# A change to a kernel

A Trainium2 kernel in raw Bass for eight cores. Each change is traced through the code before it is run; then its result is given, and at the end why.

## The inputs

From the reference program:

~~~python
kernel_name = 'mk_seq_preln_d1_jaxref_1024_e7882f'
def setup_inputs(seed: int = 0):
    np.random.seed(seed)
    _w = jnp.asarray
    def _L0_attn_setup():
        import jax, jax.numpy as jnp
        import numpy as np
        import math
        EMBED_DIM = 1024
        NUM_HEADS = 16
        NUM_KV_HEADS = 16
        DEPTH = 12
        HEAD_DIM = EMBED_DIM // NUM_HEADS // 2
        LAMBDA_INIT = 0.8 - 0.6 * math.exp(-0.3 * DEPTH)
        EPS = 1e-05
        THETA = 0.0001
        def rope(q):
            b, s, h, d = q.shape
            pos = jnp.arange(s, dtype=jnp.float32)[:, None]
            freq = 1.0 / THETA ** (2.0 * jnp.arange(d // 2, dtype=jnp.float32) / d)
            ang = pos * freq
            cos = jnp.cos(ang)[None, :, None, :].astype(q.dtype)
            sin = jnp.sin(ang)[None, :, None, :].astype(q.dtype)
            qr = q.reshape(b, s, h, d // 2, 2)
            q0, q1 = (qr[..., 0], qr[..., 1])
            out = jnp.stack([q0 * cos - q1 * sin, q0 * sin + q1 * cos], axis=-1)
            return out.reshape(q.shape)
        key = jax.random.key(seed)
        ks = jax.random.split(key, 10)
        d = EMBED_DIM
        sd = 1.0 / math.sqrt(d)
        return {'x': jax.random.normal(ks[0], (1, 2048, d), dtype=jnp.float32), 'Wq': jax.random.normal(ks[1], (d, d), dtype=jnp.float32) * sd, 'Wk': jax.random.normal(ks[2], (d, d), dtype=jnp.float32) * sd, 'Wv': jax.random.normal(ks[3], (d, d), dtype=jnp.float32) * sd, 'Wo': jax.random.normal(ks[4], (d, d), dtype=jnp.float32) * sd, 'lambda_q1': jax.random.normal(ks[5], (HEAD_DIM,), dtype=jnp.float32) * 0.1, 'lambda_k1': jax.random.normal(ks[6], (HEAD_DIM,), dtype=jnp.float32) * 0.1, 'lambda_q2': jax.random.normal(ks[7], (HEAD_DIM,), dtype=jnp.float32) * 0.1, 'lambda_k2': jax.random.normal(ks[8], (HEAD_DIM,), dtype=jnp.float32) * 0.1, 'subln_g': jnp.ones((2 * HEAD_DIM,), dtype=jnp.float32)}
    _L0_attn_in = _L0_attn_setup()
    def _L0_ffn_setup():
        import jax, jax.numpy as jnp
        import numpy as np
        B, S, D, E = (4, 4096, 1024, 8)
        key = jax.random.key(seed)
        ks = jax.random.split(key, 6)
        scale = 1.0 / np.sqrt(D)
        return {'tokens': jax.random.normal(ks[0], (B, S, D), dtype=jnp.float32), 'gate_w': jax.random.normal(ks[1], (D, E), dtype=jnp.float32) * scale, 'w0': jax.random.normal(ks[2], (D, D), dtype=jnp.float32) * scale, 'b0': jax.random.normal(ks[3], (D,), dtype=jnp.float32) * 0.01, 'w1': jax.random.normal(ks[4], (D, D), dtype=jnp.float32) * scale, 'b1': jax.random.normal(ks[5], (D,), dtype=jnp.float32) * 0.01}
    _L0_ffn_in = _L0_ffn_setup()
    _d = {
        "L0_attn_x": _L0_attn_in["x"],
        "L0_attn_Wq": _L0_attn_in["Wq"],
        "L0_attn_Wk": _L0_attn_in["Wk"],
        "L0_attn_Wv": _L0_attn_in["Wv"],
        "L0_attn_Wo": _L0_attn_in["Wo"],
        "L0_attn_lambda_q1": _L0_attn_in["lambda_q1"],
        "L0_attn_lambda_k1": _L0_attn_in["lambda_k1"],
        "L0_attn_lambda_q2": _L0_attn_in["lambda_q2"],
        "L0_attn_lambda_k2": _L0_attn_in["lambda_k2"],
        "L0_attn_subln_g": _L0_attn_in["subln_g"],
        "L0_ffn_gate_w": _L0_ffn_in["gate_w"],
        "L0_ffn_w0": _L0_ffn_in["w0"],
        "L0_ffn_b0": _L0_ffn_in["b0"],
        "L0_ffn_w1": _L0_ffn_in["w1"],
        "L0_ffn_b1": _L0_ffn_in["b1"],
    }
    _x0 = _d["L0_attn_x"]
    _d["L0_attn_x"] = jax.random.normal(jax.random.fold_in(jax.random.key(seed), 1), (4, 4096, 1024), dtype=_x0.dtype)
    del _x0
    return _d
~~~

## The kernel

This version passes the check below. Parts that the changes do not touch are left out, as marked.

~~~python
import numpy as np
import ml_dtypes
import concourse.bass as bass
import concourse.mybir as mybir
from concourse.bass_utils import run_bass_kernel_spmd
from contextlib import ExitStack
F32 = mybir.dt.float32
BF16 = mybir.dt.bfloat16
I32 = mybir.dt.int32
AF = mybir.ActivationFunctionType
ALU = mybir.AluOpType
AX = mybir.AxisListType
B, S, D = 4, 4096, 1024
QT = 2048
NT = 32
NCH = 8
LAMBDA_INIT = 0.8 - 0.6 * float(np.exp(-3.6))
EPS = 1e-5
SCALE = float(1.0 / np.sqrt(32.0))
NU = 32
US = 2 * NT
NTL = NU * US
RING = 12
GROUP = 4
XB = 8
BURSTS = (2, 4, 7)
CUTS = (0, 3, 6, NCH)
NORM_STEP = 25
ROOT_STEP = 20
ROOT_BITS = float(0x5F3759DF)
class Count:
    def __init__(self):
        self.n = 0
    def up(self, by=1):
        self.n += by
        return self.n
def unit_order():
    order = [(p, qc) for p in range(4) for qc in range(3)]
    order += [(p, qc) for qc in range(2) for p in (4, 5)]
    order += [(p, qc) for qc in range(2) for p in (6, 7)]
    order += [(p, 2) for p in range(4, 8)]
    order += [(p, 3) for p in range(8)]
    return order
ORDER = unit_order()
FRESH = [u == 0 or ORDER[u][0] != ORDER[u - 1][0] for u in range(32)]
TAIL_AT = (19 * 8, 19 * 8 + 34, 19 * 8 + 68)
CHUNK_AT = {19: 0, 23: 1, 27: 2}
def unit(u):
    return ORDER[u]
def load_number(u):
    return sum(FRESH[:u + 1]) - 1
def last_unit(n):
    return max(u for u in range(NU) if load_number(u) == n)
def key_seq(u, m):
    return 2 * load_number(u) + m
def key_end(ks):
    return (2 * last_unit(ks // 2) + ks % 2 + 1) * NT
def value_seq(u):
    return load_number(u)
def value_end(vs):
    return (2 * last_unit(vs) + 2) * NT
def chunk_stored(qc, b, u):
    return 16 * sum(1 for v in range(u + 1) if ORDER[v][1] == qc and v % 2 == b)
def norm_of(u):
    if u < 15 and u % 5 in (1, 2, 3):
        return (u // 5 + 1, u % 5 - 1)
    return None
def side_of(u, k):
    g = 8 * u + k
# ... lines 70 to 79 left out
    return ()
def burst_of(u, ls):
    slot, r = ls // 8, ls % 8
    places = (3, 4, 7) if slot == 3 and norm_of(u) else BURSTS
    return (slot, places.index(r)) if u < NU and r in places else (None, None)
def tail_slot(u, k):
    for c in range(3):
        if 0 <= 8 * u + k - TAIL_AT[c] < 34:
            return c, 8 * u + k - TAIL_AT[c]
    return None, None
def tail_of(c, s):
    if s < 8:
# ... lines 92 to 101 left out
    return ()
def part_of(u, ls):
    slot, b = burst_of(u, ls)
    labels = side_of(u, slot) if slot is not None else ()
    if len(labels) == 1:
        return labels[0], CUTS[b], CUTS[b + 1]
    if len(labels) == 2:
        c, s = tail_slot(u, slot)
        n = 3 * (s - 9) + b
        if n < 16:
# ... lines 112 to 114 left out
            return ("g", c, t), 4 * n - 8, 4 * n - 4
    return None, 0, 0
def value_order():
    values, sums, k, g = [], [], 0, 0
    for i in range(NTL + US):
        u, ls = i // US, i % US
        busy = part_of(u, ls)[0]
        due, group = [], None
        if not busy and g < NTL // GROUP and i >= GROUP * g + GROUP + 1:
            group = g
# ... lines 125 to 134 left out
def last_labels():
    order = []
    for t in range(4):
        order += [("e", 3, 0, t, 0), ("e", 3, 0, t, 1)]
        if t < 3:
            order.append(("g", 3, t))
        if t == 2:
            order.append(("g", 3, 3))
    return order + [("e", 3, 1, t, h) for t in range(4) for h in range(2)]
LAST = last_labels()
LAST_OUT = [("wo", 3, t, h) for t in range(4) for h in range(2)]
def use_numbers():
    use, rot = {}, {}
    def add(label):
        use[label] = len(use)
        if label[0] in "kq" and label[-1] == 1:
            rot[label[:3]] = len(rot)
# ... lines 152 to 167 left out
    first = len(use)
    for u in range(NU + 1):
        for ls in range(US):
            if ls == NORM_STEP and norm_of(u):
                add(("n",) + norm_of(u))
            label, lo, hi = part_of(u, ls)
            if label and lo == 0:
                add(label)
# ... lines 176 to 179 left out
USE, ROT, FIRST_MAIN, FIRST_END = use_numbers()
VALUES, SUMS = value_order()
def stored_all(kind, q, b):
    return 32 * sum(1 for k, r in ROT.items() if k[:2] == (kind, q) and r % 2 == b)
def square_set(q, ev):
    if q == 0:
        return ((0, None), (0, ("n", 0, 0)), (1, None))[ev]
    return ((0, ("n", 0, 1) if q == 1 else ("n", q - 1, 2)),
            (1, ("n", 0, 2) if q == 1 else ("n", q - 1, 1)),
            (0, ("n", q, 0)))[ev]
def build_program():
    nc = bass.Bass("TRN2", target_bir_lowering=False)
    def din(name, shape, dt=F32):
        return nc.dram_tensor(name, shape, dt, kind="ExternalInput").ap()
    def dint(name, shape, dt=BF16):
        return nc.dram_tensor(name, shape, dt, kind="Internal").ap()
# ... lines 196 to 205 left out
    gvec_d = din("gvec", [128, 1])
    lamv_d = din("lamv", [1, 128])
    cos_d = din("cosT", [128, S], BF16)
    sin_d = din("sinT", [128, S], BF16)
    identb_d = din("identb", [128, 128], BF16)
    identf_d = din("identf", [128, 128])
    ones32_d = din("ones32", [128, 32], BF16)
    blk8_d = din("blk8", [128, 32], BF16)
    out_d = nc.dram_tensor("out", [QT, D], F32, kind="ExternalOutput").ap()
    K_s = dint("K_s", [4, 2, 128, S])
    Q_s = dint("Q_s", [4, 2, 128, QT])
    V_s = dint("V_s", [8, 128, NT * 128])
    M_s = dint("M_s", [4, 8, 512])
    attn_s = dint("attn_s", [D, QT])
    st = ExitStack()
    def sem(name):
        return st.enter_context(nc.semaphore(name))
    def sb(scope, name, shape, dt):
        return scope.enter_context(nc.sbuf_tensor(name, shape, dt))
    def ps(scope, name, shape, dt):
        return scope.enter_context(nc.psum_tensor(name, shape, dt))
    s_cst = sem("s_cst")
    s_idb = sem("s_idb")
    s_lam = sem("s_lam")
    s_tab = [sem(f"s_tab{i}") for i in range(4)]
    s_wk = sem("s_wk")
    s_wq = sem("s_wq")
    s_wv = sem("s_wv")
    s_xld = [sem(f"s_xld{i}") for i in range(XB)]
    s_var = sem("s_var")
    s_lnl = sem("s_lnl")
    s_rstd = sem("s_rstd")
    s_nmr = sem("s_nmr")
    s_h = sem("s_h")
    s_tr = sem("s_tr")
    s_ht = sem("s_ht")
    s_pu = sem("s_pu")
    s_pe = sem("s_pe")
    s_re = sem("s_re")
    s_rt = sem("s_rt")
    s_sqt = sem("s_sqt")
    s_sqv = sem("s_sqv")
    s_kst = [[sem(f"s_kst{q}_{b}") for b in range(2)] for q in range(4)]
    s_qst = [[sem(f"s_qst{q}_{b}") for b in range(2)] for q in range(4)]
    s_vst = [[sem(f"s_vst{q}_{b}") for b in range(2)] for q in range(4)]
    s_mp = sem("s_mp")
    s_ml = sem("s_ml")
    s_ms = sem("s_ms")
    s_mr = sem("s_mr")
    s_mst = sem("s_mst")
    s_kz = sem("s_kz")
    s_kld = [sem(f"s_kld{i}") for i in range(3)]
    s_qld = [sem(f"s_qld{i}") for i in range(3)]
    s_vld = [sem(f"s_vld{i}") for i in range(2)]
    s_smm = sem("s_smm")
    s_se = sem("s_se")
    s_satt = sem("s_satt")
    s_zb = sem("s_zb")
    s_xy = sem("s_xy")
    s_zf = sem("s_zf")
    s_can = sem("s_can")
    s_ast = [[sem(f"s_ast{i}_{b}") for b in range(2)] for i in range(4)]
    s_w2 = sem("s_w2")
    s_atl = sem("s_atl")
    s_x1l = [sem(f"s_x1l{i}") for i in range(4)]
    s_r2 = sem("s_r2")
    s_h2 = sem("s_h2")
    s_h2t = sem("s_h2t")
    s_g1 = sem("s_g1")
    s_g2 = sem("s_g2")
    s_ge = sem("s_ge")
    s_sil = sem("s_sil")
    s_y = sem("s_y")
    s_tt = sem("s_tt")
    s_te = sem("s_te")
    s_fin = [sem(f"s_fin{i}") for i in range(4)]
    s_out = [sem(f"s_out{i}") for i in range(4)]
    s_dv = sem("s_dv")
    identb = sb(st, "identb_s", [128, 128], BF16)
    identf = sb(st, "identf_s", [128, 128], F32)
    ones32 = sb(st, "ones32_s", [128, 32], BF16)
    blk8 = sb(st, "blk8_s", [128, 32], BF16)
    ones8 = sb(st, "ones8", [8, 512], BF16)
    gvec = sb(st, "gvec_s", [128, 1], F32)
    gg = sb(st, "gg_s", [128, 1], F32)
    lamv = sb(st, "lamv_s", [128, 128], F32)
    lamp = sb(st, "lamp", [128, 64], F32)
    lamr = sb(st, "lamr", [128, 8], F32)
    lamneg = sb(st, "lamneg", [128, 1], F32)
    mx = sb(st, "mx", [32, 16], F32)
    red = sb(st, "red", [128, 1], F32)
    mv = sb(st, "mv", [128, 16], F32)
    bst = sb(st, "bst", [128, 24], F32)
    rst = sb(st, "rst", [128, 16], F32)
    rsp = sb(st, "rsp", [128, 32], F32)
    Kb = [sb(st, f"Kb{i}", [128, S], BF16) for i in range(3)]
    xvs = ExitStack()
    xb = [sb(xvs, f"xb{i}", [128, D], F32) for i in range(4)]
    xvs.close()
    Vb = [sb(st, f"Vb{i}", [128, NT * 128], BF16) for i in range(2)]
    Qb = [[sb(st, f"Qb{i}_{m}", [128, 512], BF16) for m in range(2)] for i in range(3)]
    xs = sb(st, "xs", [128, 512], F32)
    asum = sb(st, "asum", [128, 512], F32)
    zt = sb(st, "zt", [128, 512], F32)
    zp = sb(st, "zp", [128, 16], F32)
    zr = sb(st, "zr", [64, 16], F32)
    zq = sb(st, "zq", [128, 16], F32)
    zm = sb(st, "zm", [128, 16], F32)
    zl = sb(st, "zl", [128, 16], F32)
    zi = sb(st, "zi", [128, 16], F32)
    zrep = zt
    hbs = ExitStack()
    hb = [sb(hbs, f"hb{i}", [128, D], BF16) for i in range(2)]
    hbs.close()
    t1 = [sb(st, f"t1_{i}", [128, 512], F32) for i in range(2)]
    anbuf = [sb(st, f"anbuf{i}", [128, 512], BF16) for i in range(2)]
    pts = ExitStack()
    pt = sb(pts, "pt", [128, RING * 1024], BF16)
    pts.close()
    xbs = ExitStack()
    xb += [sb(xbs, f"xb{i}", [128, D], F32) for i in range(4, XB)]
    xbs.close()
    hold = ExitStack()
    sb(hold, "ring_space", [128, RING * 1024], BF16)
    p1 = ExitStack()
    hT = sb(p1, "hT", [128, NCH * S], BF16)
    cosT = sb(p1, "cos_s", [128, S], BF16)
    sinT = sb(p1, "sin_s", [128, S], BF16)
    wk = sb(p1, "wk_s", [128, NCH * 256], BF16)
    wq = sb(p1, "wq_s", [128, NCH * 256], BF16)
    wv = sb(p1, "wv_s", [128, NCH * 256], BF16)
    tec = sb(p1, "tec", [128, 512], F32)
    tes = sb(p1, "tes", [128, 512], F32)
    tos = sb(p1, "tos", [128, 512], F32)
# ... lines 340 to 380 left out
    PRO_BANKS = (psP, psX, psY, psZ, pr[0], pr[1])
    OUT_BANKS = (psX, psY, psZ, psP, pn[0], pn[1], pn[2], pn[3])
    END_BANKS = (psZ, psP, pn[0], pn[1], pn[2], pn[3])
    def bank_of(label):
        k = USE[label]
        if k < FIRST_MAIN:
            return PRO_BANKS[k % 6]
        if k < FIRST_END:
            return psP
        if label in LAST_OUT:
            return OUT_BANKS[LAST_OUT.index(label)]
        return END_BANKS[LAST.index(label) % 6]
    def taken_before(label):
        k = USE[label]
        if k < FIRST_MAIN:
            return max(k - 5, 0)
        if k < FIRST_END:
            return k
        n = LAST.index(label)
        return USE[LAST_OUT[2 + n] if n < 6 else LAST[n - 6]] + 1
    def tanh_of(c, e, t):
        return h2[t % 2] if c < 3 or t < 2 else h2f[t % 2]
    hT_v = hT.rearrange("p (c t) -> p c t", c=NCH)
    attn_v = attn_s.rearrange("(g p) t -> p g t", p=128)
    def sync_program(sp):
        def load_tile(t):
            if t >= XB:
                sp.wait_ge(s_h, t - XB + 1)
            sp.dma_start(out=xb[t % XB][:, :], in_=x_d[t * 128:(t + 1) * 128, :]
                         ).then_inc(s_xld[t % XB], 16)
# ... lines 411 to 442 left out
        def load_values(u):
            vs, p = value_seq(u), unit(u)[0]
            for i in range(2):
                sp.wait_ge(s_vst[p // 2][i], 128)
            if vs >= 2:
                sp.wait_ge(s_satt, value_end(vs - 2))
            sp.dma_start(out=Vb[vs % 2][:, :], in_=V_s[p, :, :]).then_inc(s_vld[vs % 2], 16)
# ... lines 450 to 465 left out
        def load_shifts(u):
            p = unit(u)[0]
            q, b = p // 2, u % 3
            sp.wait_ge(s_mst, 16 * (q + 1))
            for m in range(2):
                for hd in range(2):
                    m8 = 4 * (p % 2) + 2 * hd + m
                    sp.dma_start(out=Qb[b][m][64 * hd + 32:64 * hd + 33, :],
                                 in_=M_s[q, m8:m8 + 1, :]).then_inc(s_qld[b], 16)
        def load_chunk(c):
            n = NCH if c < 3 else NCH - 1
            for b in range(2):
                sp.wait_ge(s_ast[c][b], chunk_stored(c, b, NU - 1 if c < 3 else NU - 2))
            if c == 0:
                sp.wait_ge(s_w2, 16)
# ... lines 481 to 484 left out
            for t in range(4):
# ... lines 486 to 488 left out
                sp.dma_start(out=x1[t][:, :], in_=x_d[r:r + 128, :]).then_inc(s_x1l[t], 16)
        for u in range(NU):
            new = FRESH[u]
            if new:
# ... lines 493 to 510 left out
    def tensor_program(te):
        te.wait_ge(s_idb, 16)
        def open_use(label):
            if taken_before(label) > 0:
                te.wait_ge(s_pe, taken_before(label))
            return bank_of(label)
# ... lines 517 to 538 left out
        def norms(q, ev):
            bank = open_use(("n", q, ev))
            sq = (sqA, sqB)[square_set(q, ev)[0]]
            c0 = 4 if ev == 1 else 0
            te.wait_ge(s_sqv, ROT[("q", q, 3) if ev == 2 else ("k", q, c0 + 3)] + 1)
            for j in range(4):
                mm = te.matmul(bank[32 * j:32 * j + 32, :], blk8[:, :], sq[j][:, :],
                               start=True, stop=True, tile_position=(0, 32 * j),
                               skip_group_check=True)
            mm.then_inc(s_pu, 1)
# ... lines 549 to 624 left out
        def out_proj(label, lo, hi):
            _, c, t, h = label
            bank = open_use(label) if lo == 0 else bank_of(label)
            if lo == 0:
                te.wait_ge(s_w2, 16 * 6)
                te.wait_ge(s_atl, 16 * (c + 1))
            for cc in range(lo, hi):
                mm = te.matmul(bank[:, :], attT[:, cc * 512 + t * 128:cc * 512 + t * 128 + 128],
                               wo[:, cc * D + h * 512:cc * D + h * 512 + 512],
                               start=(cc == 0), stop=(cc == NCH - 1), skip_group_check=True)
            if hi == NCH:
                mm.then_inc(s_pu, 1)
        def turn_h2(label, lo, hi):
            _, c, t, a = label
            bank = open_use(label) if lo == 0 else bank_of(label)
            if lo == 0:
                te.wait_ge(s_h2, 4 * c + t + 1)
            for j in range(lo // 2, hi // 2):
                f = (4 * a + j) * 128
                mm = te.transpose(bank[:, j * 128:j * 128 + 128], h2[t % 2][:, f:f + 128], identf[:, :])
            if hi == NCH:
                mm.then_inc(s_pu, 1)
# ... lines 647 to 659 left out
        def expert(label, lo, hi):
            _, c, e, t, h = label
            bank = open_use(label) if lo == 0 else bank_of(label)
            if lo == 0:
                te.wait_ge(s_h2t, 8 * c + 2 * t + 2)
            for cc in range(lo, hi):
                mm = te.matmul(bank[:, :], h2T[t][:, cc * 128:cc * 128 + 128],
                               wT[e][:, cc * D + h * 512:cc * D + h * 512 + 512],
                               start=(cc == 0), stop=(cc == NCH - 1), skip_group_check=True)
            if hi == NCH:
                mm.then_inc(s_pu, 1)
        def side(label, lo, hi):
            kind = label[0]
            if kind in "kqv":
                project(label, lo, hi)
            elif kind == "wo":
                out_proj(label, lo, hi)
            elif kind == "t":
                turn_h2(label, lo, hi)
            elif kind == "g":
                gate(label, lo, hi)
            else:
                expert(label, lo, hi)
        for i in range(NTL + US):
            u, ls = i // US, i % US
            if i < NTL:
                score_tile(i)
            if SUMS[i] is not None:
                sum_tiles(SUMS[i])
            for k in VALUES[i]:
                value_tile(k)
            if u < NU and ls == NORM_STEP and norm_of(u):
                norms(norm_of(u)[0], norm_of(u)[1])
            label, lo, hi = part_of(u, ls)
            if label:
                side(label, lo, hi)
        def last_proj(t, h, lo, hi):
            bank = bank_of(("wo", 3, t, h))
            for cc in range(lo, hi):
                mm = te.matmul(bank[:, :], attT[:, cc * 512 + t * 128:cc * 512 + t * 128 + 128],
                               wo[:, cc * D + h * 512:cc * D + h * 512 + 512],
                               start=(cc == 0), stop=(cc == NCH - 1), skip_group_check=True)
            return mm
# ... lines 703 to 719 left out
        last_proj(1, 1, 0, NCH - 1)
        te.wait_ge(s_zf, 2 * NU)
        last_proj(1, 0, 0, NCH - 1)
        te.wait_ge(s_xy, 2 * NU)
        last_proj(0, 0, 0, NCH - 1)
        last_proj(0, 1, 0, NCH - 1)
        te.wait_ge(s_can, NU)
        for t in range(4):
            for h in range(2):
# ... lines 729 to 735 left out
    def vector_program(ve):
        dv = Count()
        def step(inst):
            inst.then_inc(s_dv, 1)
            ve.wait_ge(s_dv, dv.up())
        def inverse_root(y, x, a):
            step(ve.tensor_scalar(y.bitcast(I32), x.bitcast(I32), -0.5, ROOT_BITS, op0=ALU.mult,
                                  op1=ALU.add))
            for _ in range(3):
                step(ve.scalar_tensor_tensor(a, y, -0.5, y, op0=ALU.mult, op1=ALU.mult))
                step(ve.tensor_tensor(a, a, x, op=ALU.mult))
                step(ve.scalar_tensor_tensor(y, a, 1.5, y, op0=ALU.add, op1=ALU.mult))
        ve.memset(ones8[:, :], 1.0)
        def lambda_products():
            ve.wait_ge(s_cst, 80)
            ve.tensor_scalar(gg[:, :], gvec[:, :], float(1.0 - LAMBDA_INIT), None, op0=ALU.mult)
            ve.tensor_tensor(lamp[:, 0:32], lamv[:, 0:32], lamv[:, 32:64], op=ALU.mult)
            step(ve.tensor_tensor(lamp[:, 32:64], lamv[:, 64:96], lamv[:, 96:128], op=ALU.mult))
            ve.reduce_sum(lamr[:, 0:1], lamp[:, 0:32], axis=AX.X)
            ve.reduce_sum(lamr[:, 1:2], lamp[:, 32:64], axis=AX.X).then_inc(s_lam, 1)
        def lambda_weight():
            ve.wait_ge(s_lam, 2)
            step(ve.tensor_tensor(lamr[:, 4:5], lamr[:, 2:3], lamr[:, 3:4], op=ALU.subtract))
            step(ve.tensor_scalar(lamneg[:, :], lamr[:, 4:5], float(LAMBDA_INIT), -1.0, op0=ALU.add,
                                  op1=ALU.mult))
        def stats(t):
            a, o = t % XB, 2 * (t % XB)
            b0 = 12 * (t % 2)
            ve.wait_ge(s_xld[a], 16 * (t // XB + 1))
            ve.bn_stats(bst[:, b0:b0 + 6], xb[a][:, 0:512])
            step(ve.bn_stats(bst[:, b0 + 6:b0 + 12], xb[a][:, 512:1024]))
            step(ve.bn_aggr(mv[:, o:o + 2], bst[:, b0:b0 + 12]))
            ve.tensor_scalar(rsp[:, a:a + 1], mv[:, o + 1:o + 2], float(EPS), None, op0=ALU.add
                             ).then_inc(s_var, 1)
        def shift(t):
            a, o = t % XB, 2 * (t % XB)
            ve.wait_ge(s_rstd, t + 1)
            ve.tensor_scalar(rsp[:, 16 + a:17 + a], mv[:, o:o + 1], rsp[:, 8 + a:9 + a], -1.0,
                             op0=ALU.mult, op1=ALU.mult).then_inc(s_nmr, 1)
        def rotate(label):
# ... lines 776 to 790 left out
        def keep_values(label):
            _, q, vt = label
            ve.wait_ge(s_pu, USE[label] + 1)
            if vt >= 2:
                ve.wait_ge(s_vst[q][vt % 2], 16 * (vt // 2))
            elif q >= 1:
                ve.wait_ge(s_vst[q - 1][vt % 2], 128)
            ve.tensor_copy(vst[vt % 2][:, :], bank_of(label)[:, :]).then_inc(s_pe, 1)
        def largest(q, ev):
            label = ("n", q, ev)
            ve.wait_ge(s_pu, USE[label] + 1)
            ve.reduce_max(red[:, :], bank_of(label)[:, :], axis=AX.X).then_inc(s_pe, 1)
            ve.wait_ge(s_pe, USE[label] + 1)
            for j in range(4):
                i = ve.tensor_copy(mx[:, 4 * ev + j:4 * ev + j + 1], red[32 * j:32 * j + 32, :])
            step(i)
        def shift_product():
            ve.reduce_max(mx[:, 12:13], mx[:, 0:8], axis=AX.X)
            step(ve.reduce_max(mx[:, 13:14], mx[:, 8:12], axis=AX.X))
            ve.tensor_tensor(mx[:, 14:15], mx[:, 12:13], mx[:, 13:14], op=ALU.mult).then_inc(s_mp, 1)
        def shift_row(q):
            ve.wait_ge(s_ms, q + 1)
            if q >= 1:
                ve.wait_ge(s_mst, 16 * q)
            ve.tensor_scalar(mrow[:, :], ones8[:, :], mx[0:8, 15:16], -1.0, op0=ALU.mult,
                             op1=ALU.mult).then_inc(s_mr, 1)
        for t in range(3):
            stats(t)
        shift(0)
        for t in range(NT + 5):
            if t + 1 < NT:
                shift(t + 1)
            if t + 3 < NT:
                stats(t + 3)
            if t == 3:
                lambda_products()
            if t == 6:
                lambda_weight()
            c, part = (t - 1) // 4 - 1, (t - 1) % 4
            if c < 0:
                continue
            if part == 0:
                rotate(("k", 0, c, 0))
                rotate(("k", 0, c, 1))
            elif part == 1 and c < 4:
                rotate(("q", 0, c, 0))
                rotate(("q", 0, c, 1))
            elif part >= 2:
                keep_values(("v", 0, 2 * c + part - 2))
            if c == 4 and part == 1:
                largest(0, 0)
                largest(0, 2)
        largest(0, 1)
        shift_product()
        shift_row(0)
        def take_sums(n):
            if n % 2 == 0 and n >= 2:
                ve.wait_ge(s_can, n // 2)
            ve.wait_ge(s_zb, (n + 1) * NT // GROUP)
            ve.transpose(zt[:, :], psZ[:, :]).then_inc(s_zf, 1)
            ve.wait_ge(s_zf, n + 1)
        def take_values(n):
            ve.wait_ge(s_satt, (n + 1) * NT)
            step(ve.tensor_copy(xs[:, :], psX[:, :]))
            ve.tensor_tensor(asum[:, :], xs[:, :], psY[:, :], op=ALU.add).then_inc(s_xy, 1)
        def invert():
            zt3 = zt.rearrange("p (b r) -> p b r", r=32)
            step(ve.tensor_tensor(zr[0:64, :], zt3[0:64, :, 0], zt3[64:128, :, 0], op=ALU.add))
            step(ve.reciprocal(zr[0:64, :], zr[0:64, :]))
            for part in range(4):
                h0 = 32 * (part // 2)
                i = ve.tensor_copy(zq[32 * part:32 * part + 32, :], zr[h0:h0 + 32, :])
            step(i)
        def spread(small):
            step(ve.transpose(zrep.rearrange("p (b r) -> p b r", r=32)[:, :, :],
                              small[:, :].unsqueeze(2).to_broadcast([128, 16, 32])))
        def first_map(u):
            ve.wait_ge(s_xy, 2 * u + 1)
            step(ve.tensor_tensor(t1[u % 2][:, :], asum[:, :], zrep[:, :], op=ALU.mult))
        def second_map(u):
            ve.wait_ge(s_xy, 2 * u + 2)
            step(ve.tensor_tensor(xs[:, :], asum[:, :], zrep[:, :], op=ALU.mult))
            step(ve.scalar_tensor_tensor(t1[u % 2][:, :], xs[:, :], lamneg[:, 0:1], t1[u % 2][:, :],
                                         op0=ALU.mult, op1=ALU.add))
        def turn_squares(u):
            step(ve.tensor_tensor(xs[:, :], t1[u % 2][:, :], t1[u % 2][:, :], op=ALU.mult))
            step(ve.transpose(zt[:, :], xs[:, :]))
        def mean_square():
            step(ve.reduce_sum(zp[:, :], zt.rearrange("p (b r) -> p b r", r=32)[:, :, :], axis=AX.X))
            for g in range(4):
                h0 = 64 * (g // 2)
                step(ve.tensor_tensor(zm[32 * g:32 * g + 32, :], zp[h0:h0 + 32, :],
                                      zp[h0 + 32:h0 + 64, :], op=ALU.add))
            step(ve.tensor_scalar(zm[:, :], zm[:, :], 1.0 / 64, float(EPS), op0=ALU.mult, op1=ALU.add))
        def finish_unit(u):
            spread(zi)
            if u >= 2:
                p, qc = unit(u - 2)
                ve.wait_ge(s_ast[qc][u % 2], chunk_stored(qc, u % 2, u - 2))
            dst = anbuf[u % 2][:, :]
            if u == NU - 1:
                ve.wait_ge(s_pu, USE[("wo", 2, 3, 1)] + 1)
                dst = attT[:, (NCH - 1) * 512:NCH * 512]
            ve.scalar_tensor_tensor(dst, t1[u % 2][:, :], gg[:, 0:1], zrep[:, :],
                                    op0=ALU.mult, op1=ALU.mult).then_inc(s_can, 1)
        def add_residual(label):
            _, c, t, h = label
            ve.wait_ge(s_pu, USE[label] + 1)
            ve.wait_ge(s_x1l[t], 16 * (c + 1))
            ve.tensor_tensor(x1[t][:, h * 512:h * 512 + 512], bank_of(label)[:, :],
                             x1[t][:, h * 512:h * 512 + 512], op=ALU.add).then_inc(s_pe, 1)
        def keep_turned(label):
            _, c, t, a = label
            ve.wait_ge(s_pu, USE[label] + 1)
            if 4 * c + t >= 2:
                ve.wait_ge(s_h2t, 2 * (4 * c + t - 2) + a + 1)
            ve.tensor_copy(h2f[t % 2][:, a * 512:a * 512 + 512], bank_of(label)[:, :]
                           ).then_inc(s_pe, 1)
        def keep_logits(label):
            _, c, t = label
            ve.wait_ge(s_pu, USE[label] + 1)
            ve.tensor_copy(lg[:, 8 * t:8 * t + 8], bank_of(label)[:, 0:8]).then_inc(s_pe, 1)
        def keep_expert(label):
            _, c, e, t, h = label
            ve.wait_ge(s_pu, USE[label] + 1)
            if e == 0 and c >= 1 and h == 0:
                ve.wait_ge(s_out[t], 16 * c)
            if e == 1:
                ve.wait_ge(s_y, 8 * c + t + 1)
            ve.tensor_tensor(zb[t][:, h * 512:h * 512 + 512], bank_of(label)[:, :],
                             bbc[e][:, h * 512:h * 512 + 512], op=ALU.add).then_inc(s_pe, 1)
        def take(label):
            kind = label[0]
            if kind in "kq":
                rotate(label)
            elif kind == "v":
                keep_values(label)
            elif kind == "wo":
                add_residual(label)
            elif kind == "t":
                keep_turned(label)
            elif kind == "g":
                keep_logits(label)
            else:
                keep_expert(label)
        def stats2(c, t):
            ve.wait_ge(s_pe, USE[("wo", c, t, 1)] + 1)
            ve.bn_stats(bst[:, 0:6], x1[t][:, 0:512])
            step(ve.bn_stats(bst[:, 6:12], x1[t][:, 512:1024]))
            step(ve.bn_aggr(mv[:, 2 * t:2 * t + 2], bst[:, 0:12]))
            if t == 3:
                step(ve.tensor_scalar(rst[:, 0:4], mv[:, 0:8].rearrange("p (t k) -> p t k", k=2)[:, :, 1],
                                      float(EPS), None, op0=ALU.add))
                inverse_root(rst[:, 4:8], rst[:, 0:4], rst[:, 8:12])
        def normalize2(c, t):
            if 4 * c + t >= 2:
                ct = (c, t - 2) if t >= 2 else (c - 1, t + 2)
                ve.wait_ge(s_pu, USE[("t", ct[0], ct[1], 1)] + 1)
            ve.tensor_scalar(h2[t % 2][:, :], x1[t][:, :], mv[:, 2 * t:2 * t + 1], rst[:, 4 + t:5 + t],
                             op0=ALU.subtract, op1=ALU.mult).then_inc(s_h2, 1)
        def first_choice(c):
# ... lines 952 to 967 left out
        def gate_factors(c):
            ve.wait_ge(s_ge, 2 * c + 2)
            step(ve.reduce_sum(gs[:, 20:24], lgd.rearrange("p (t e) -> p t e", e=8)[:, :, :], axis=AX.X))
            step(ve.reciprocal(gs[:, 24:28], gs[:, 20:24]))
            ve.scalar_tensor_tensor(gs[:, 32:36], gs[:, 4:8], 0.5, gs[:, 24:28], op0=ALU.mult,
                                    op1=ALU.mult)
            step(ve.tensor_tensor(gs[:, 28:32], gs[:, 12:16], gs[:, 40:44], op=ALU.mult))
            step(ve.scalar_tensor_tensor(gs[:, 36:40], gs[:, 28:32], 0.5, gs[:, 24:28], op0=ALU.mult,
                                         op1=ALU.mult))
        def mix(c, e, t):
            ve.wait_ge(s_sil, 8 * c + 4 * e + t + 1)
            step(ve.scalar_tensor_tensor(zb[t][:, :], tanh_of(c, e, t)[:, :], 1.0, zb[t][:, :],
                                         op0=ALU.add, op1=ALU.mult))
        def add_expert(c, e, t):
            dst = (x1[t], zb[t])[e]
            ve.scalar_tensor_tensor(dst[:, :], zb[t][:, :], gs[:, 32 + 4 * e + t:33 + 4 * e + t],
                                    x1[t][:, :], op0=ALU.mult, op1=ALU.add).then_inc(s_y, 1)
        def after(c, s):
            if s < 8 and s % 2 == 1:
                stats2(c, s // 2)
            if s == 8:
                normalize2(c, 0)
                normalize2(c, 1)
            if s in (9, 11):
                normalize2(c, (s - 5) // 2)
            if s == 15:
                first_choice(c)
            if s in (17, 19, 21, 23):
                mix(c, 0, (s - 17) // 2)
            if s == 18:
                gate_factors(c)
                add_expert(c, 0, 0)
            if s in (19, 21, 23):
                add_expert(c, 0, (s - 17) // 2)
            if s in (26, 28, 30, 32):
                mix(c, 1, (s - 26) // 2)
                add_expert(c, 1, (s - 26) // 2)
        for i in range(NTL + US):
            u, ls = i // US, i % US
            if ls == 1 and u >= 1:
                take_sums(2 * u - 1)
            if ls == 33 and u < NU:
                take_sums(2 * u)
            if ls == 3 and u >= 1:
                take_values(2 * u - 1)
            if ls == 35 and u < NU:
                take_values(2 * u)
            label, lo, hi = part_of(u, ls)
            if label and hi == NCH:
                take(label)
            slot, b = burst_of(u, ls)
            if b == 2 and tail_slot(u, slot)[0] is not None:
                after(*tail_slot(u, slot))
            if (ls == 8 and u >= 1) or (ls == 40 and u < NU):
                invert()
                spread(zq)
            if ls == 8 and u >= 1:
                second_map(u - 1)
            if ls == 16 and u >= 1:
                turn_squares(u - 1)
                mean_square()
            if ls == ROOT_STEP and u >= 1:
                inverse_root(zi[:, :], zm[:, :], zl[:, :])
            if ls == 40 and u < NU:
                first_map(u)
            if u < NU and ls == NORM_STEP and norm_of(u):
                largest(norm_of(u)[0], norm_of(u)[1])
                if norm_of(u)[1] == 2:
                    shift_product()
            if ls == 28 and u >= 1:
                finish_unit(u - 1)
            if ls == 31 and u < NU and norm_of(u) and norm_of(u)[1] == 2:
                shift_row(norm_of(u)[0])
        def stats_last(t):
            ve.wait_ge(s_pe, USE[("wo", 3, t, 1)] + 1)
            ve.bn_stats(bst[:, 0:6], x1[t][:, 0:512])
            step(ve.bn_stats(bst[:, 6:12], x1[t][:, 512:1024]))
            step(ve.bn_aggr(mv[:, 2 * t:2 * t + 2], bst[:, 0:12]))
            step(ve.tensor_scalar(rst[:, t:t + 1], mv[:, 2 * t + 1:2 * t + 2], float(EPS), None,
                                  op0=ALU.add))
            inverse_root(rst[:, 4 + t:5 + t], rst[:, t:t + 1], rst[:, 8 + t:9 + t])
            ve.tensor_scalar(rst[:, 12 + t:13 + t], mv[:, 2 * t:2 * t + 1], rst[:, 4 + t:5 + t], -1.0,
                             op0=ALU.mult, op1=ALU.mult).then_inc(s_r2, 1)
        def add_half(t, h):
            ve.wait_ge(s_sil, 28 + 2 * t + h + 1)
            f = slice(h * 512, h * 512 + 512)
            step(ve.scalar_tensor_tensor(zb[t][:, f], tanh_of(3, 1, t)[:, f], 1.0, zb[t][:, f],
                                         op0=ALU.add, op1=ALU.mult))
            ve.scalar_tensor_tensor(zb[t][:, f], zb[t][:, f], gs[:, 36 + t:37 + t], x1[t][:, f],
                                    op0=ALU.mult, op1=ALU.add).then_inc(s_y, 1)
        for t in range(4):
            take(("wo", 3, t, 0))
            take(("wo", 3, t, 1))
            stats_last(t)
        for label in LAST:
            take(label)
            if label == ("g", 3, 3):
                first_choice(3)
            if label == ("e", 3, 0, 3, 1):
                gate_factors(3)
                for t in range(2):
                    mix(3, 0, t)
                    add_expert(3, 0, t)
            if label[0] == "e" and label[2] == 1:
                t, h = label[3], label[4]
                if h == 0 and t >= 1:
                    add_half(t - 1, 1)
                if h == 1:
                    if t < 2:
                        mix(3, 0, t + 2)
                        add_expert(3, 0, t + 2)
                    add_half(t, 0)
        add_half(3, 1)
    def scalar_program(sc):
        def lambda_exps():
            sc.wait_ge(s_lam, 1)
            sc.activation(lamr[:, 2:3], lamr[:, 0:1], AF.Exp)
            sc.activation(lamr[:, 3:4], lamr[:, 1:2], AF.Exp).then_inc(s_lam, 1)
        def rstd(t):
            a = t % XB
            sc.wait_ge(s_var, t + 1)
            sc.activation(rsp[:, 24 + a:25 + a], rsp[:, a:a + 1], AF.Ln).then_inc(s_lnl, 1)
            sc.wait_ge(s_lnl, t + 1)
            sc.activation(rsp[:, 8 + a:9 + a], rsp[:, 24 + a:25 + a], AF.Exp, scale=-0.5
                          ).then_inc(s_rstd, 1)
        def normalize(t):
            a, b = t % XB, t % 2
            sc.wait_ge(s_nmr, t + 1)
            if t >= 2:
                sc.wait_ge(s_tr, t - 1)
            sc.activation(hb[b][:, :], xb[a][:, :], AF.Identity, bias=rsp[:, 16 + a:17 + a],
                          scale=rsp[:, 8 + a:9 + a]).then_inc(s_h, 1)
        def keep_turned(t):
            sc.wait_ge(s_tr, t + 1)
            sc.copy(hT_v[:, :, t * 128:(t + 1) * 128],
                    trb[t % 2].rearrange("p (c f) -> p c f", c=NCH)[:, :, :]).then_inc(s_ht, 1)
        rstd(0)
        rstd(1)
        for t in range(NT):
            normalize(t)
            if t >= 1:
                keep_turned(t - 1)
            if t + 2 < NT:
                rstd(t + 2)
            if t == 5:
                lambda_exps()
        keep_turned(NT - 1)
        def shift_root(q):
            sc.wait_ge(s_mp, q + 1)
            sc.activation(mx[:, 14:15], mx[:, 14:15], AF.Ln).then_inc(s_ml, 1)
            sc.wait_ge(s_ml, q + 1)
            sc.activation(mx[:, 15:16], mx[:, 14:15], AF.Exp, scale=0.5).then_inc(s_ms, 1)
        def gate_exp(c):
            sc.wait_ge(s_g1, c + 1)
            sc.activation(lgd[:, :], lgd[:, :], AF.Exp).then_inc(s_ge, 1)
            sc.wait_ge(s_g2, c + 1)
            sc.activation(gs[:, 40:44], gs[:, 16:20], AF.Exp).then_inc(s_ge, 1)
        def tanh_half(c, e, t):
            sc.wait_ge(s_pe, USE[("e", c, e, t, 1)] + 1)
            if c == 3:
                sc.wait_ge(s_h2t, 32)
            elif e == 0 and t < 2:
                sc.wait_ge(s_pu, USE[("t", c, t + 2, 1)] + 1)
            else:
                sc.wait_ge(s_y, 8 * c + 4 * e + t - 1)
            sc.activation(tanh_of(c, e, t)[:, :], zb[t][:, :], AF.Tanh, scale=0.5).then_inc(s_sil, 1)
        def between(c, s):
            if s == 16:
                gate_exp(c)
            if s in (17, 19, 21, 23):
                tanh_half(c, 0, (s - 17) // 2)
            if s in (26, 28, 30, 32):
                tanh_half(c, 1, (s - 26) // 2)
        shift_root(0)
        sc.wait_ge(s_pe, FIRST_MAIN)
        for i in range(NTL + US):
            u, ls = i // US, i % US
            p, r = i % 2, i % RING
            if i < NTL:
                sc.wait_ge(s_smm, i + 1)
                if i >= RING and (i - RING) % GROUP == 0:
                    sc.wait_ge(s_zb, (i - RING) // GROUP + 1)
                    sc.wait_ge(s_satt, i - RING + GROUP)
                sc.activation(pt[:, r * 1024:r * 1024 + 1024], psS[:, p * 1024:p * 1024 + 1024],
                              AF.Exp, scale=SCALE).then_inc(s_se, 1)
            if ls == 29 and u < NU and norm_of(u) and norm_of(u)[1] == 2:
                shift_root(norm_of(u)[0])
            slot, b = burst_of(u, ls)
            if b == 1 and tail_slot(u, slot)[0] is not None:
                between(*tail_slot(u, slot))
        def normalize_last(t):
            sc.wait_ge(s_r2, t + 1)
            if t < 2:
                sc.wait_ge(s_y, 20 + t + 3)
            else:
                sc.wait_ge(s_tt, 2 * (t - 2) + 2)
            sc.activation(h2[t % 2][:, :], x1[t][:, :], AF.Identity, bias=rst[:, 12 + t:13 + t],
                          scale=rst[:, 4 + t:5 + t]).then_inc(s_h2, 1)
        def keep_last(t):
            for a, bank in ((0, psX), (1, psY)):
                sc.wait_ge(s_tt, 2 * t + a + 1)
                sc.wait_ge(s_h2t, 2 * (12 + t - 2) + a + 1)
                sc.copy(h2f[t % 2][:, a * 512:a * 512 + 512], bank[:, :]).then_inc(s_te, 1)
        def tanh_last(t, h):
            f = slice(h * 512, h * 512 + 512)
            sc.wait_ge(s_pe, USE[("e", 3, 1, t, h)] + 1)
            sc.wait_ge(s_y, (25, 26, 27, 30)[t])
            sc.activation(tanh_of(3, 1, t)[:, f], zb[t][:, f], AF.Tanh, scale=0.5).then_inc(s_sil, 1)
        for t in range(4):
            normalize_last(t)
            keep_last(t)
        gate_exp(3)
        for t in range(4):
            tanh_half(3, 0, t)
        for t in range(4):
            for h in range(2):
                tanh_last(t, h)
    def gpsimd_program(gp):
        def load_weight(kind, q):
            dst, src, done = {"k": (wk, wk_d, s_wk), "q": (wq, wq_d, s_wq), "v": (wv, wv_d, s_wv)}[kind]
            if q >= 1:
                last = {"k": ("k", q - 1, 7, 1), "q": ("q", q - 1, 3, 1), "v": ("v", q - 1, 15)}
                gp.wait_ge(s_pu, USE[last[kind]] + 1)
            gp.dma_start(out=dst.rearrange("p (c f) -> p c f", c=NCH)[:, :, :],
                         in_=src.rearrange("(c p) f -> p c f", p=128)[:, :, q * 256:q * 256 + 256]
                         ).then_inc(done, 16)
        for kind in "kqv":
            load_weight(kind, 0)
        for b in range(3):
            gp.memset(Kb[b][:, :], 1.0)
            for m in range(2):
                i = gp.memset(Qb[b][m][:, :], 0.0)
        i.then_inc(s_kz, 1)
        stored = [None, None]
        def rotate(kind, q, c):
            r = ROT[(kind, q, c)]
            b = r % 2
            done = (s_kst if kind == "k" else s_qst)[q][b]
            gp.wait_ge(s_pe, USE[(kind, q, c, 1)] + 1)
            if stored[b] is not None:
                gp.wait_ge(stored[b][0], stored[b][1])
            gp.tensor_tensor(Est[b][:, :], tec[:, :], tos[:, :], op=ALU.subtract).then_inc(s_re, 1)
            gp.tensor_tensor(Ost[b][:, :], tes[:, :], toc[:, :], op=ALU.add).then_inc(s_rt, 1)
            gp.wait_ge(s_re, r + 1)
            gp.wait_ge(s_rt, r + 1)
            dram = K_s if kind == "k" else Q_s
            for e, src in ((0, Est[b]), (1, Ost[b])):
                gp.dma_start(out=dram[q, e, :, c * 512:c * 512 + 512], in_=src[:, :]
                             ).then_inc(done, 16)
            n = stored[b][1] if stored[b] is not None and stored[b][0] is done else 0
            stored[b] = (done, n + 32)
            ev = 2 if kind == "q" else c // 4
            if c % 4 == 0 and square_set(q, ev)[1]:
                gp.wait_ge(s_pu, USE[square_set(q, ev)[1]] + 1)
            sq = (sqA, sqB)[square_set(q, ev)[0]][c % 4]
            gp.tensor_tensor(sqe[:, :], Est[b][:, :], Est[b][:, :], op=ALU.mult)
            gp.tensor_tensor(sqo[:, :], Ost[b][:, :], Ost[b][:, :], op=ALU.mult).then_inc(s_sqt, 1)
            gp.wait_ge(s_sqt, r + 1)
            gp.tensor_tensor(sq[:, :], sqe[:, :], sqo[:, :], op=ALU.add).then_inc(s_sqv, 1)
            gp.wait_ge(s_sqv, r + 1)
        def store_values(q, vt):
            b = vt % 2
            gp.wait_ge(s_pe, USE[("v", q, vt)] + 1)
            gp.dma_start(out=V_s.rearrange("r p f -> p r f")[:, 2 * q:2 * q + 2, vt * 256:vt * 256 + 256],
                         in_=vst[b].rearrange("p (r f) -> p r f", r=2)[:, :, :]
                         ).then_inc(s_vst[q][b], 16)
        def store_row(q):
            gp.wait_ge(s_mr, q + 1)
            gp.dma_start(out=M_s[q, :, :], in_=mrow[:, :]).then_inc(s_mst, 16)
        for c in range(NCH):
            rotate("k", 0, c)
            if c < 4:
# ... lines 1240 to 1245 left out
        def store_unit(u):
            p, qc = unit(u)
            gp.wait_ge(s_can, u + 1)
            gp.dma_start(out=attn_s[p * 128:(p + 1) * 128, qc * 512:qc * 512 + 512],
                         in_=anbuf[u % 2][:, :]).then_inc(s_ast[qc][u % 2], 16)
# ... lines 1251 to 1264 left out
        def cast_turned(c, t, a):
            if c < 3:
                gp.wait_ge(s_pe, USE[("t", c, t, a)] + 1)
            else:
                gp.wait_ge(s_te, 2 * t + a + 1)
            if c >= 1 and a == 0:
                gp.wait_ge(s_pu, USE[("e", c - 1, 1, t, 1)] + 1)
            gp.tensor_copy(h2T[t][:, a * 512:a * 512 + 512], h2f[t % 2][:, a * 512:a * 512 + 512]
                           ).then_inc(s_h2t, 1)
        def store_out(c, t):
            r = c * 512 + t * 128
            gp.wait_ge(s_y, 8 * c + 4 + t + 1)
            gp.dma_start(out=out_d[r:r + 128, :], in_=zb[t][:, :]).then_inc(s_out[t], 16)
        for u in range(NU + 1):
            for slot in range(8):
                for label in side_of(u, slot) if u < NU else ():
                    if label[0] in "kq" and label[3] == 1:
                        rotate(label[0], label[1], label[2])
                    if label[0] == "v":
                        store_values(label[1], label[2])
                    if label[0] == "t":
                        cast_turned(label[1], label[2], label[3])
                if slot == 3 and 1 <= u < NU:
                    store_unit(u - 1)
                if slot == 4 and u < NU and norm_of(u) and norm_of(u)[1] == 2:
                    store_row(norm_of(u)[0])
                c, s = tail_slot(u, slot)
# ... lines 1292 to 1303 left out
        def _(sync):
            sync_program(sync)
        @block.tensor
        def _(tensor):
            tensor_program(tensor)
        @block.vector
        def _(vector):
            vector_program(vector)
        @block.scalar
        def _(scalar):
            scalar_program(scalar)
        @block.gpsimd
        def _(gpsimd):
            gpsimd_program(gpsimd)
    st.close()
    return nc
def _rope_tables():
    d = 32
    e = (2.0 * np.arange(d // 2, dtype=np.float32) / np.float32(d)).astype(np.float32)
    freq = (np.float32(1.0) / (np.float32(0.0001) ** e)).astype(np.float32)
    pos = np.arange(S, dtype=np.float32)[:, None]
    ang = (pos * freq[None, :]).astype(np.float32)
    return np.cos(ang).astype(np.float32), np.sin(ang).astype(np.float32)
def _quads(w):
    v = w.reshape(D, 4, 8, 16, 2).transpose(0, 1, 4, 2, 3)
    return np.ascontiguousarray(v.reshape(D, D))
_NC_CACHE = {}
def kernel(L0_attn_x, L0_attn_Wq, L0_attn_Wk, L0_attn_Wv, L0_attn_Wo,
           L0_attn_lambda_q1, L0_attn_lambda_k1, L0_attn_lambda_q2, L0_attn_lambda_k2,
           L0_attn_subln_g, L0_ffn_gate_w, L0_ffn_w0, L0_ffn_b0, L0_ffn_w1, L0_ffn_b1):
    def f32(a):
        return np.ascontiguousarray(np.asarray(a, dtype=np.float32))
# ... lines 1336 to 1340 left out
    shared = {
# ... lines 1342 to 1345 left out
        "gvec": np.tile(f32(L0_attn_subln_g), 2).reshape(128, 1), "lamv": lamv,
        "identb": ident.astype(ml_dtypes.bfloat16), "identf": ident,
        "ones32": np.ones((128, 32), dtype=np.float32).astype(ml_dtypes.bfloat16),
        "blk8": np.tile(np.kron(np.eye(8, dtype=np.float32), np.ones((16, 1), dtype=np.float32)),
# ... lines 1350 to 1355 left out
    for core in range(8):
# ... lines 1357 to 1361 left out
        m["cosT"] = np.ascontiguousarray(np.tile(cosT[order].T, (8, 1))).astype(ml_dtypes.bfloat16)
        m["sinT"] = np.ascontiguousarray(np.tile(sinT[order].T, (8, 1))).astype(ml_dtypes.bfloat16)
# ... lines 1364 to 1366 left out
    for core in range(8):
# ... lines 1368 to 1371 left out
~~~

## The check

Each version is built for the chip and then run in the instruction-level simulator with its race detector on. The run must end, and the outputs must be finite and agree with the reference within bounds. A version can fail by a data race, a semaphore race, a deadlock, NaN or inf, wrong values, a read of memory that it has not written, or a refusal by the build. The simulator fills memory that was never written with NaN and refuses most reads of bytes that still belong to an earlier tile. The race detector takes semaphore waits and drains, with what follows from them, as order. Queue order serves between TensorE's matmuls and transposes, except in the row-tile case below; on another engine it does not order a compute instruction's write after an earlier compute instruction's read, whatever the distance. It also counts as data races, when nothing orders them, two engines on one PSUM bank and 32-partition quadrant, reads included; two matmuls from different row tiles of one tiling mode into one bank and quadrant; and two Pool instructions in which different Q7 cores both read or both write the same 16 partitions, the cores being counted from each operand's start partition. A wait on an engine's compute instruction covers its earlier compute instructions. Most reads of SBUF or PSUM bytes last written under another tensor's name are refused, padding included.

## Change 1, to the kernel above

~~~diff
--- before.py
+++ after.py
@@ -263,11 +263,16 @@
     s_zb = sem("s_zb")
     s_xy = sem("s_xy")
     s_zf = sem("s_zf")
+    s_cu = sem("s_cu")
+    s_cl = sem("s_cl")
+    s_cr = sem("s_cr")
     s_can = sem("s_can")
     s_ast = [[sem(f"s_ast{i}_{b}") for b in range(2)] for i in range(4)]
     s_w2 = sem("s_w2")
     s_atl = sem("s_atl")
     s_x1l = [sem(f"s_x1l{i}") for i in range(4)]
+    s_v2 = sem("s_v2")
+    s_l2 = sem("s_l2")
     s_r2 = sem("s_r2")
     s_h2 = sem("s_h2")
     s_h2t = sem("s_h2t")
@@ -276,6 +281,7 @@
     s_ge = sem("s_ge")
     s_sil = sem("s_sil")
     s_y = sem("s_y")
+    s_nm = sem("s_nm")
     s_tt = sem("s_tt")
     s_te = sem("s_te")
     s_fin = [sem(f"s_fin{i}") for i in range(4)]
@@ -875,14 +881,20 @@
         def turn_squares(u):
             step(ve.tensor_tensor(xs[:, :], t1[u % 2][:, :], t1[u % 2][:, :], op=ALU.mult))
             step(ve.transpose(zt[:, :], xs[:, :]))
-        def mean_square():
+        def mean_square(u):
             step(ve.reduce_sum(zp[:, :], zt.rearrange("p (b r) -> p b r", r=32)[:, :, :], axis=AX.X))
             for g in range(4):
                 h0 = 64 * (g // 2)
                 step(ve.tensor_tensor(zm[32 * g:32 * g + 32, :], zp[h0:h0 + 32, :],
                                       zp[h0 + 32:h0 + 64, :], op=ALU.add))
-            step(ve.tensor_scalar(zm[:, :], zm[:, :], 1.0 / 64, float(EPS), op0=ALU.mult, op1=ALU.add))
+            i = ve.tensor_scalar(zm[:, :], zm[:, :], 1.0 / 64, float(EPS), op0=ALU.mult, op1=ALU.add)
+            if u < NU - 1:
+                step(i)
+            else:
+                i.then_inc(s_cu, 1)
         def finish_unit(u):
+            if u == NU - 1:
+                ve.wait_ge(s_cr, 1)
             spread(zi)
             if u >= 2:
                 p, qc = unit(u - 2)
@@ -1025,8 +1037,8 @@
                 second_map(u - 1)
             if ls == 16 and u >= 1:
                 turn_squares(u - 1)
-                mean_square()
-            if ls == ROOT_STEP and u >= 1:
+                mean_square(u - 1)
+            if ls == ROOT_STEP and 1 <= u < NU:
                 inverse_root(zi[:, :], zm[:, :], zl[:, :])
             if ls == 40 and u < NU:
                 first_map(u)
@@ -1043,11 +1055,8 @@
             ve.bn_stats(bst[:, 0:6], x1[t][:, 0:512])
             step(ve.bn_stats(bst[:, 6:12], x1[t][:, 512:1024]))
             step(ve.bn_aggr(mv[:, 2 * t:2 * t + 2], bst[:, 0:12]))
-            step(ve.tensor_scalar(rst[:, t:t + 1], mv[:, 2 * t + 1:2 * t + 2], float(EPS), None,
-                                  op0=ALU.add))
-            inverse_root(rst[:, 4 + t:5 + t], rst[:, t:t + 1], rst[:, 8 + t:9 + t])
-            ve.tensor_scalar(rst[:, 12 + t:13 + t], mv[:, 2 * t:2 * t + 1], rst[:, 4 + t:5 + t], -1.0,
-                             op0=ALU.mult, op1=ALU.mult).then_inc(s_r2, 1)
+            ve.tensor_scalar(rst[:, t:t + 1], mv[:, 2 * t + 1:2 * t + 2], float(EPS), None, op0=ALU.add
+                             ).then_inc(s_v2, 1)
         def add_half(t, h):
             ve.wait_ge(s_sil, 28 + 2 * t + h + 1)
             f = slice(h * 512, h * 512 + 512)
@@ -1117,6 +1126,12 @@
             sc.activation(mx[:, 14:15], mx[:, 14:15], AF.Ln).then_inc(s_ml, 1)
             sc.wait_ge(s_ml, q + 1)
             sc.activation(mx[:, 15:16], mx[:, 14:15], AF.Exp, scale=0.5).then_inc(s_ms, 1)
+        def last_root():
+            sc.activation(zl[0:8, 0:1], ones8[:, 0:1], AF.Ln)
+            sc.wait_ge(s_cu, 1)
+            sc.activation(zl[:, :], zm[:, :], AF.Ln).then_inc(s_cl, 1)
+            sc.wait_ge(s_cl, 1)
+            sc.activation(zi[:, :], zl[:, :], AF.Exp, scale=-0.5).then_inc(s_cr, 1)
         def gate_exp(c):
             sc.wait_ge(s_g1, c + 1)
             sc.activation(lgd[:, :], lgd[:, :], AF.Exp).then_inc(s_ge, 1)
@@ -1156,7 +1171,18 @@
             if b == 1 and tail_slot(u, slot)[0] is not None:
                 between(*tail_slot(u, slot))
         def normalize_last(t):
+            sc.wait_ge(s_v2, t + 1)
+            sc.activation(rst[:, 8 + t:9 + t], rst[:, t:t + 1], AF.Ln).then_inc(s_l2, 1)
+            sc.activation(mv[:, 8 + t:9 + t], mv[:, 2 * t:2 * t + 1], AF.Identity, scale=-1.0
+                          ).then_inc(s_nm, 1)
+            sc.wait_ge(s_l2, t + 1)
+            sc.activation(rst[:, 4 + t:5 + t], rst[:, 8 + t:9 + t], AF.Exp, scale=-0.5
+                          ).then_inc(s_r2, 1)
             sc.wait_ge(s_r2, t + 1)
+            sc.wait_ge(s_nm, 2 * t + 1)
+            sc.activation(rst[:, 12 + t:13 + t], mv[:, 8 + t:9 + t], AF.Identity,
+                          scale=rst[:, 4 + t:5 + t]).then_inc(s_nm, 1)
+            sc.wait_ge(s_nm, 2 * t + 2)
             if t < 2:
                 sc.wait_ge(s_y, 20 + t + 3)
             else:
@@ -1173,9 +1199,11 @@
             sc.wait_ge(s_pe, USE[("e", 3, 1, t, h)] + 1)
             sc.wait_ge(s_y, (25, 26, 27, 30)[t])
             sc.activation(tanh_of(3, 1, t)[:, f], zb[t][:, f], AF.Tanh, scale=0.5).then_inc(s_sil, 1)
+        last_root()
         for t in range(4):
             normalize_last(t)
             keep_last(t)
+        sc.activation(zl[0:8, 0:1], ones8[:, 0:1], AF.Tanh)
         gate_exp(3)
         for t in range(4):
             tanh_half(3, 0, t)
~~~

### Trace

1. The hunks in order.
 - Six semaphores are added: `s_cu`, `s_cl`, `s_cr`, `s_v2`, `s_l2`, `s_nm`.
 - `mean_square(u)`: its last `tensor_scalar` on `zm` increments `s_cu` for unit 31 and is a `step` otherwise.
 - `finish_unit(31)` waits `s_cr >= 1` before `spread(zi)`.
 - The `inverse_root(zi, zm, zl)` call is skipped at u = 32.
 - `stats_last` ends at the `rst[:, t:t+1]` write with `s_v2`. Its root and its `rst[:, 12+t]` product are removed.
 - `last_root` on ScalarE uses `ones8`, `zl`, `zm`, `zi`.
 - `normalize_last` computes `rst[:, 8+t]`, `mv[:, 8+t]`, `rst[:, 4+t]`, `rst[:, 12+t]`.
 - `last_root()` is called after the scalar loop, and a Tanh into `zl[0:8, 0:1]` precedes `gate_exp(3)`.

2. Semaphore total. The printed list holds 109 names: 18 up to `s_xld`, 31 up to `s_sqv`, 55 with the `kst/qst/vst` sets, 69 with the load sets, 84 with `s_ast`, 109 with `s_dv`. Six more give 115. The Trainium skill's overview gives 256 per NeuronCore, so there is room. No buffer is added.

3. `mean_square` call sites. The only printed call becomes `mean_square(u - 1)` with u from 1 to 32. For u = 1 the argument is 0, so the last instruction is a `step`. For u = 31 it is 30, a `step`, and `inverse_root` runs at ls 20. For u = 32 it is 31: `s_cu` goes to 1 and ls 20 is skipped, since `1 <= u < NU` is false. The four `zm` quarters are each stepped before the final scaling. After it, VectorE touches neither `zm` nor `zl` again.

4. Can `s_cr` deadlock? VectorE at u = 32, ls = 28 waits `s_cr >= 1`. ScalarE gives it after `sc.wait_ge(s_cu, 1)`, and VectorE gave `s_cu` at ls = 16, before the wait. ScalarE reaches `last_root` once its loop ends. In u = 32 it issues no exps (`i < NTL` fails), and `burst_of(32, ..)` returns `(None, None)`, so `between` is not called. Its last exp needs tensor work for tile 2047, not unit 31's finish. VectorE's `take_sums(63)` and `take_values(63)` need only TensorE's trailing groups. No cycle appears in the printed lines.

5. Data through `last_root`. `zm` is written by VectorE and read after `s_cu`. `zl` is written by Ln with `s_cl`, waited before Exp reads it. `zi` is written by Exp with `s_cr`, waited before `spread(zi)`. The earlier reader of `zi`, `spread(zi)` for unit 30 at u = 31, ls 28, was stepped before `s_cu` was issued. `zm` is a mean of squares plus 1e-5, so Ln is finite, and `exp(-0.5 * ln)` is the inverse root the Newton steps approximated.

6. The first Ln, `sc.activation(zl[0:8, 0:1], ones8[:, 0:1], AF.Ln)`, comes before the `s_cu` wait. Who wrote `ones8`? `ve.memset(ones8[:, :], 1.0)`, VectorE's first instruction. Every later VectorE semaphore that ScalarE waited on covers it. Both operands span partitions 0 to 7, and Ln(1) is 0.

7. Could that write meet VectorE's `inverse_root` use of `zl` at u = 31, ls 20? ScalarE's tile 2044 waits `s_satt >= 2044 - 12 + 4 = 2036`, so value tile 2035 is done. That tile is in half 63 (2016 to 2047), which reuses `psX`/`psY` after `take_values(62)` at u = 31, ls 35. `value_tile`, where TensorE waits for that, is left out. Without such a wait the unmodified kernel would race in PSUM, and it is stated to pass. `take_values(62)` lies after ls 20 on VectorE, whose root operations are all stepped. The order follows from that chain, though its middle link is not printed.

8. Could the first Ln clash with the second, which writes all of `zl`? Both are ScalarE writes. The first has no increment, and `s_cu` says nothing of it. The check's words deny queue order to a write after an earlier read on one engine; this pair is a write after a write, and neither instruction reads `zl`. The Trainium skill's PSUM page calls ScalarE's queue strict FIFO, and its ScalarE page says back-to-back ACTIVATEs overlap by about 93 ns, without saying how two writes land. A strict detector could flag it, so this stays open. The value is safe if the later write lands last, and the `s_cl` wait, which covers earlier ScalarE instructions, orders both before the Exp.

9. The Tanh write into `zl[0:8, 0:1]` follows Exp's read of `zl`, the write-after-read the detector does reject. Is there a path? Exp increments `s_cr`; VectorE waits for it in `finish_unit(31)`; VectorE then runs `stats_last(t)` and increments `s_v2`; ScalarE waits `s_v2 >= 1` in `normalize_last(0)`. The Tanh comes after all four `normalize_last` calls. The pair closes through `s_cr` and `s_v2`.

10. `stats_last`. The step after `bn_aggr` stays, so `bst` and `mv` are settled before `rst[:, t]` is formed. For t + 1, `bst` is overwritten after the stepped `bn_aggr`. Columns `mv[:, 2t:2t+2]` are disjoint per t and reach column 7. The final instruction's `s_v2` counts 1 to 4, matching `t + 1`. The removed `s_r2` covered `x1[t]` too; `s_v2` comes after the same reads of `x1[t]` and after the `s_pe` wait on `("wo", 3, t, 1)`, so it covers the residual writes.

11. `normalize_last`, by t.
 - t = 0: wait `s_v2 >= 1`; Ln to `rst[:, 8]`, `s_l2` = 1; negated mean to `mv[:, 8]`, `s_nm` = 1; wait `s_l2 >= 1`; Exp to `rst[:, 4]`, `s_r2` = 1; waits `s_r2 >= 1`, `s_nm >= 1`; product to `rst[:, 12]`, `s_nm` = 2; wait `s_nm >= 2`.
 - t = 2: `s_nm` is 5 and then 6, against waits of 5 and 6.
 - t = 3: columns `rst[:, 11]`, `mv[:, 11]`, `rst[:, 7]`, `rst[:, 15]`; `s_nm` 7 and 8. `mv` and `rst` have 16 columns.
 Each read has its own wait, and each new semaphore is incremented by one engine, so no semaphore race shows.

12. Old users of those columns. `mv[:, 8:12]` served phase 1's `stats`/`shift`, long before. `rst[:, 4:12]` served `stats2(2, 3)` and `normalize2(2, ..)` on VectorE, all earlier than the `s_v2` instruction. No printed VectorE code reads them afterwards; `first_choice` is partly left out, and its printed companions use `gs`, `lg` and `lgd`.

13. Operands. The Trainium skill's ScalarE page allows scale as an immediate or a `[128, 1]` pointer, and `rst[:, 4+t:5+t]` is one. All of `normalize_last`'s operands are fp32 SBUF at four-byte offsets. The product equals `-mean * rstd`, the bias wanted by the final Identity.

14. Later waits. `normalize_last` still waits `s_y` 23 and 24, or `s_tt`, before writing `h2`. `keep_last` is unchanged. `turn_last` is partly left out; `s_h2` still rises once per t. VectorE no longer does the root work after `stats_last`, and nothing printed uses those results on it.

15. Weighing. Dependencies, counts and columns agree, and the finite values follow the same formula. The riskiest new access is the unsignalled Ln write to `zl[0:8, 0:1]` ahead of the full Ln write; a data race there is the one possible fault. The harder hazard on that buffer, Tanh after Exp's read, is closed by `finish_unit`'s `ve.wait_ge(s_cr, 1)` with `sc.wait_ge(s_v2, t + 1)`. The forecast is a pass, with the write-after-write pair as the reservation.

Verdict before the run: it passes the check (chance of passing: 71 in 100).

### Result

The version failed with a data race.

~~~text
RaceCondition: Single-core race (core 0)
WRITE(zl) without proper synchronization with prior op WRITE(zl) which is Activation instruction #2217, but this WRITE is only synchronized with Activation instructions through #2216.
Prior Instruction I-40319 : ACT Activation out=[dt.float32@zl_set:[[16, 8], [1, 1]]] in=[dt.bfloat16@ones8_set:[[512, 8], [1, 1]], 0, 1, 0] func=ActivationFunctionType.Ln 
Current Instruction I-40321 : ACT Activation out=[dt.float32@zl_set:[[16, 128], [1, 16]]] in=[dt.float32@zm_set:[[16, 128], [1, 16]], 0, 1, 0] func=ActivationFunctionType.Ln  update:S[s_cl]++1
~~~

## Trying a fix

Step 8 found this pair: instruction #2217, the `ones8` Ln, is unsignalled, and the full Ln on `zl` is ordered only through #2216. The first Ln must increment `s_cl` and be waited for before the second, and the wait before Exp must then count 2.

~~~diff
--- before.py
+++ after.py
@@ -1128,8 +1128,9 @@
             sc.activation(mx[:, 15:16], mx[:, 14:15], AF.Exp, scale=0.5).then_inc(s_ms, 1)
         def last_root():
-            sc.activation(zl[0:8, 0:1], ones8[:, 0:1], AF.Ln)
+            sc.activation(zl[0:8, 0:1], ones8[:, 0:1], AF.Ln).then_inc(s_cl, 1)
             sc.wait_ge(s_cu, 1)
+            sc.wait_ge(s_cl, 1)
             sc.activation(zl[:, :], zm[:, :], AF.Ln).then_inc(s_cl, 1)
-            sc.wait_ge(s_cl, 1)
+            sc.wait_ge(s_cl, 2)
             sc.activation(zi[:, :], zl[:, :], AF.Exp, scale=-0.5).then_inc(s_cr, 1)
         def gate_exp(c):
~~~

The first Ln now completes before the full write of `zl` starts, and Exp waits for both increments. Only ScalarE touches `s_cl`, its second increment follows the wait for 1, and neither wait can deadlock. The later Tanh write is ordered after Exp's read through `s_cr` and `s_v2`. What remains is a fault that the first one hid, in the `mv` and `rst` columns or the left-out lines; the printed waits cover those columns, so a pass is likely. Chance of passing: 88 in 100.

The patched version passed the check.

The run confirms the pair closed: the dummy Ln still issues before the `s_cu` wait, and its completion is now waited for. The patch cures the fault, and the dummy Ln stays ahead of the `s_cu` wait. It was not run on a chip. "The first Ln must increment `s_cl`" is too strong: another semaphore, or scratch outside `zl`, would also separate the writes.

## Why change 1 failed

The message supplies the rule: the second of two ScalarE writes of the same bytes must follow a wait or a drain that covers the first one's completion, and queue order does not serve. Before the change ScalarE never wrote `zl` in the printed code. VectorE wrote it in `inverse_root`, where `step` made each instruction wait for its own `s_dv` count.

On a chip the harm is unclear. The PSUM page calls ScalarE's queue strict FIFO, while the ScalarE page says back-to-back ACTIVATEs overlap by about 93 ns. The dummy's Ln(1) would have to land after the full Ln to spoil `zl`.

The trace in hindsight. Step 8 quoted the right pair, saw that the first Ln "has no increment, and `s_cu` says nothing of it", and then left it open because the check's words name only a write after an earlier read. That reading was too narrow. The check also says that semaphore waits and drains count as order and that queue order serves between TensorE's matmuls and transposes, except in the row-tile case; two ScalarE writes fall outside that exemption. Asking which wait follows completion of the dummy Ln, and finding none before the second write, would have given a forecast of a data race. Step 15 instead kept the pair as a reservation under a forecast of a pass.

Step 8's remark that the `s_cl` wait orders both before the Exp is right but comes too late for the two writes. Step 9's path for the Tanh through `s_cr` and `s_v2` holds, and the patched version passed with that Tanh write left in `zl`. Step 2's count of 109 and 115 is right.

To carry over. When a warm-up activation is given a scratch output inside a live buffer, check that a wait on its own completion or on that of a later compute instruction of that engine, or a drain, precedes the next write of those bytes; on ScalarE the detector does not take queue order for it.
